# A change to a kernel

A Trainium2 kernel in raw Bass. Each change is traced through the code before it is run; then its result is given, and at the end why.

## The inputs

The reference program's inputs, by name, type and shape:

~~~text
x: float32 [16, 1024, 256]
adj: int32 [16, 1024, 1024]
L0_gnn_Wq: float32 [256, 256]
L0_gnn_bq: float32 [256]
L0_gnn_Wk: float32 [256, 256]
L0_gnn_bk: float32 [256]
L0_gnn_Wv: float32 [256, 256]
L0_gnn_bv: float32 [256]
L0_gnn_Wo: float32 [256, 256]
L0_gnn_bo: float32 [256]
L1_gnn_a_0: float32 [256, 1]
L1_gnn_a_1: float32 [256, 1]
L1_gnn_a_2: float32 [256, 1]
L1_gnn_a_3: float32 [256, 1]
~~~

## The kernel

This version passes the check below. Parts that the changes do not touch are left out, as marked.

~~~python
from contextlib import ExitStack
import concourse.bass as bass
from concourse import mybir
F = mybir.dt.float32
R = mybir.dt.float32r
BF = mybir.dt.bfloat16
I32 = mybir.dt.int32
U8 = mybir.dt.uint8
ALU = mybir.AluOpType
ACT = mybir.ActivationFunctionType
AX = mybir.AxisListType.X
P = 128
B, N, D, H = 16, 1024, 256, 8
HD = D // H
NT = N // P
KT = D // P
HG = P // HD
TILES = H * NT
GROUPS = TILES // HG
QUADS = GROUPS // 4
RING = 3
SLOTS = 8
HALF = 512
HALVES = 2 * NT
SCALE = float(HD) ** -0.5
EPS = 1e-5
BIG = 1e30
SLOPE = 0.2
ROWS = 3 * HD
STK = 3 * HG * 16
def two_graph_layers(nc, x, adj, wq, bq, wk, bk, wv, bv, wo, bo, a_cols, y):
    ctx = ExitStack()
    with ctx:
        def sb(name, shape, dt):
            return ctx.enter_context(nc.sbuf_tensor(name, shape, dt))
        def sem(name):
            return ctx.enter_context(nc.semaphore(name))
        xf = sb("xf", [P, NT, D], F)
# ... lines 39 to 43 left out
        v = sb("v", [P, NT, D], F)
        h1 = sb("h1", [P, NT, D], F)
        ot = h1[:, :, :].rearrange("p a b -> p (a b)").rearrange("p (k n) -> p k n", k=KT)
        hh = sb("hh", [P, KT, N], R)
        hl = sb("hl", [P, KT, N], R)
        hs = sb("hs", [P, 2, KT, P], F)
        ah = sb("ah", [P, 2, KT, P], R)
        al = sb("al", [P, 2, KT, P], R)
        sm = sb("sm", [P, RING, N], F)
        pt = sb("pt", [P, SLOTS, NT, P], F)
        stage = pt[:, 0:4, :, :].rearrange("p (s c) m n -> p s c (m n)", s=2).bitcast(R)
        wqh, wql = sb("wqh", [P, KT, D], R), sb("wql", [P, KT, D], R)
        wkh, wkl = sb("wkh", [P, KT, D], R), sb("wkl", [P, KT, D], R)
        wvh, wvl = sb("wvh", [P, KT, D], R), sb("wvl", [P, KT, D], R)
        wot = sb("wot", [P, KT, D], F)
        scratch = sb("scratch", [P, 2, HALF], F)
        rb = scratch[:, 0, :]
        rt = scratch[:, 1, :]
        adj_gen = scratch[:, :, :].rearrange("p a b -> p (a b)").bitcast(I32)
        eq = sb("eq", [P, N], U8)
        hg_a = sb("hg_a", [P, KT, P], F)
        bvb = sb("bvb", [P, D], F)
        bob = sb("bob", [P, D], F)
        bqc, bqs, bkc = sb("bqc", [P, KT], F), sb("bqs", [P, KT], F), sb("bkc", [P, KT], F)
        acol = sb("acol", [P, 4, KT], F)
        nacol = sb("nacol", [P, 4, KT], F)
        ident = sb("ident", [P, P], F)
        ones = sb("ones", [P, 1], F)
        mhalf = sb("mhalf", [P, NT], F)
        st = sb("st", [P, NT, 6], F)
        mv = sb("mv", [P, NT, 2], F)
        vpe = sb("vpe", [P, NT], F)
        rstd = sb("rstd", [P, NT], F)
        st1 = sb("st1", [P, NT, 6], F)
        mv1 = sb("mv1", [P, NT, 2], F)
        vpe1 = sb("vpe1", [P, NT], F)
        rstd1 = sb("rstd1", [P, NT], F)
        mn = sb("mn", [P, TILES], F)
        den = sb("den", [P, TILES], F)
        rden = sb("rden", [P, TILES], F)
        mn1 = sb("mn1", [P, NT], F)
        mnl1 = sb("mnl1", [P, NT], F)
        den1 = sb("den1", [P, NT], F)
# ... lines 87 to 91 left out
        ps = [ctx.enter_context(nc.psum_tensor(f"ps{i}", [P, N], F)) for i in range(2)]
        pT = [ctx.enter_context(nc.psum_tensor(f"pT{i}", [P, HALF], F)) for i in range(2)]
        pO = [ctx.enter_context(nc.psum_tensor(f"pO{i}", [P, HALF], F)) for i in range(2)]
# ... lines 95 to 99 left out
        w_l = sem("w_l")
        xf_in = sem("xf_in")
        x1_in = sem("x1_in")
        adj_in = [sem("adj_in0"), sem("adj_in1")]
        x1_bo = sem("x1_bo")
        mask_made = sem("mask_made")
        adj_most = sem("adj_most")
        f_stats, f_aggr, f_rstd, f_hn = sem("f_stats"), sem("f_aggr"), sem("f_rstd"), sem("f_hn")
        f_eps = sem("f_eps")
        f_tr, f_h, f_l = sem("f_tr"), sem("f_h"), sem("f_l")
        qk_mm, qk_h, qk_l = sem("qk_mm"), sem("qk_h"), sem("qk_l")
        stacked = [sem("stacked0"), sem("stacked1")]
        v_mm, v_made = sem("v_mm"), sem("v_made")
        flag_most, flag_f = sem("flag_most"), sem("flag_f")
        flag_mm, flag_made = sem("flag_mm"), sem("flag_made")
        s_mm, masked, exped = sem("s_mm"), sem("masked"), sem("exped")
        tr = [sem("tr0"), sem("tr1")]
        pt_made = [sem("pt_made0"), sem("pt_made1")]
        av = sem("av")
        r_rec, r_rows, r_tr, r_copied, normed = (sem(s) for s in (
            "r_rec", "r_rows", "r_tr", "r_copied", "normed"))
# ... lines 121 to 139 left out
        GC = 3 * 3 + 3
        x_t = x.rearrange("b (t p) d -> b p t d", p=P)
        y_t = y.rearrange("b (t p) d -> b t p d", p=P)
        adj_t = adj.rearrange("b (t p) m -> b t p m", p=P)
        def settle(eng):
            eng.sem_inc(settled, 1)
        block = ctx.enter_context(nc.Block())
        @block.sync
        def _(sp):
# ... lines 149 to 153 left out
            with nc.allow_non_contiguous_dma(reason="256 values each, once"):
                sp.dma_start(bqc[:, :], bq.rearrange("(t p) -> p t", p=P)).then_inc(w_in, 16)
                sp.dma_start(bkc[:, :], bk.rearrange("(t p) -> p t", p=P)).then_inc(w_in, 16)
                for k in range(4):
                    sp.dma_start(acol[:, k, :], a_cols[k].rearrange("(t p) o -> p (t o)", p=P)).then_inc(w_in, 16)
            def load_xf(fb):
                sp.wait_ge(f_tr, KT * fb)
                sp.dma_start(xf[:, :, :], x_t[fb]).then_inc(xf_in, 16)
            def load_adj(fb, i):
                if i >= 2:
                    sp.wait_ge(mask_made, HALVES * fb + i - 1)
                    sp.wait_ge(adj_most, HALVES * fb + i - 1)
                else:
                    sp.wait_ge(mask_made, HALVES * fb)
                    sp.wait_ge(adj_most, HALVES * fb)
                c = i % 2
                sp.dma_start(adj_half[:, c, :],
                             adj_t[fb, i // 2][:, c * HALF:(c + 1) * HALF]).then_inc(adj_in[c], 16)
            def stacks(fb):
                sp.wait_ge(s_mm, TILES * fb)
                for q in range(4):
                    dst = (ks, qs)[q % 2]
                    parts = ((0, 1, 0), (0, 0, 1))[q % 2]
                    sp.wait_ge(qk_h, 4 * fb + q + 1)
                    sp.wait_ge(qk_l, 4 * fb + q + 1)
                    for h in range(HG):
                        for row, part in enumerate(parts):
                            sp.dma_start(dst[HD * row:HD * (row + 1), HG * (q // 2) + h, :].bitcast(F),
                                         stage[HD * h:HD * (h + 1), q % 2, part, :].bitcast(F)
                                         ).then_inc(stacked[q % 2], 16)
            def general_adj(b, general, t):
                with sp.If(general > 0):
                    sp.wait_ge(g_sel, 3 * (NT * b + t))
                    sp.dma_start(adj_gen, adj_t[b, t]).then_inc(g_adj, 16)
                with sp.If(general < 1):
                    sp.sem_inc(g_adj, 16)
            def graph(b, more):
                sp.wait_ge(y_out, 16 * NT * b)
                sp.dma_start(x1[:, :, :], x_t[b]).then_inc(x1_in, 16)
                if more:
                    load_xf(b + 1)
                    stacks(b + 1)
                    load_adj(b + 1, 0)
                    load_adj(b + 1, 1)
                sp.wait_ge(flag_made, b + 1)
                settle(sp)
                general = sp.value_load(flag[0:1, 0:1], min_val=0, max_val=1)
                sp.wait_ge(normed, QUADS * (b + 1))
                settle(sp)
                general_adj(b, general, 0)
                general_adj(b, general, 1)
                for t in range(NT):
                    if more and t < NT - 1:
                        load_adj(b + 1, 2 * t + 2)
                        load_adj(b + 1, 2 * t + 3)
                    if t + 2 < NT:
                        general_adj(b, general, t + 2)
                    if t:
                        sp.wait_ge(y_made, NT * b + t)
                        sp.dma_start(y_t[b, t - 1], x1[:, t - 1, :]).then_inc(y_out, 16)
                sp.wait_ge(y_made, NT * b + NT)
                sp.dma_start(y_t[b, NT - 1], x1[:, NT - 1, :]).then_inc(y_out, 16)
# ... lines 216 to 228 left out
        def _(pool):
            nc.gpsimd.memset(ident[:, :], 0.0).then_inc(consts, 1)
            pool.wait_ge(consts, 1)
            nc.gpsimd.affine_select(out=ident[:, :], in_=ident[:, :], compare_op=ALU.not_equal, fill=1.0, base=0,
                                    pattern=[[-1, P]], channel_multiplier=1).then_inc(consts, 1)
            nc.gpsimd.memset(ones[:, :], 1.0).then_inc(consts, 1)
            nc.gpsimd.memset(mhalf[:, :], -0.5).then_inc(consts, 1)
            pool.wait_ge(consts, 4)
            def masks(fb, after_layer1):
                for i in range(HALVES):
                    t, c = i // 2, i % 2
                    pool.wait_ge(adj_in[c], 16 * (NT * fb + t + 1))
                    if after_layer1:
                        pool.wait_ge(l_masked, NT * fb - NT + t + 1)
                    settle(pool)
                    nc.gpsimd.tensor_scalar(bias[:, t, c * HALF:(c + 1) * HALF], adj_half[:, c, :],
                                            0.0, BIG, ALU.is_equal, ALU.mult).then_inc(mask_made, 1)
            def graph(b, more):
                pool.wait_ge(x1_in, 16 * (b + 1))
                nc.gpsimd.tensor_tensor(x1[:, :, :], x1[:, :, :],
                                        bob[:, None, :].to_broadcast([P, NT, D]), ALU.add).then_inc(x1_bo, 1)
                if more:
                    pool.wait_ge(f_eps, b + 2)
                    nc.gpsimd.tensor_tensor(rstd[:, :], vpe[:, :], mhalf[:, :], ALU.pow).then_inc(f_rstd, 1)
                pool.wait_ge(l_eps, b + 1)
                nc.gpsimd.tensor_tensor(rstd1[:, :], vpe1[:, :], mhalf[:, :], ALU.pow).then_inc(l_rstd, 1)
                if more:
                    masks(b + 1, True)
            pool.wait_ge(f_eps, 1)
            nc.gpsimd.tensor_tensor(rstd[:, :], vpe[:, :], mhalf[:, :], ALU.pow).then_inc(f_rstd, 1)
            masks(0, False)
            graph(0, True)
            with pool.Fori(1, B - 1) as b:
                graph(b, True)
            graph(B - 1, False)
        @block.scalar
        def _(act):
            for i, (dst, scale) in enumerate(((wqh, -SCALE), (wkh, 1.0), (wvh, 1.0))):
                act.wait_ge(w_tr, i + 1)
                nc.scalar.activation(dst[:, :, :].rearrange("p a b -> p (a b)"), (pO[0], pO[1], pT[0])[i][:, :],
                                     ACT.Copy, scale=scale).then_inc(w_h, 1)
            def front(fb, relu_h1):
                for k in range(KT):
                    act.wait_ge(f_tr, KT * fb + k + 1)
                    nc.scalar.activation(hh[:, k, :], ps[k][:, :], ACT.Relu).then_inc(f_h, 1)
                for q in range(4):
                    act.wait_ge(qk_mm, 4 * fb + q + 1)
                    if q < 2:
                        act.wait_ge(av, GROUPS * fb)
                    else:
                        act.wait_ge(stacked[q % 2], STK * (2 * fb + 1))
                    nc.scalar.activation(stage[:, q % 2, 0, :], ps[q % 2][:, :], ACT.Identity,
                                         bias=(bkc, bqs)[q % 2][:, q // 2:q // 2 + 1]).then_inc(qk_h, 1)
                    if q == 1:
                        relu_h1()
            def layer0(b):
                def exp(t):
                    act.wait_ge(masked, TILES * b + t + 1)
                    nc.scalar.activation(sm[:, t % RING, :], sm[:, t % RING, :], ACT.Exp, scale=-1.0,
                                         bias=mn[:, t:t + 1], accum_out=den[:, t:t + 1]).then_inc(exped, 1)
                def copy(t):
                    act.wait_ge(tr[0], TILES * b + t + 1)
                    if t >= SLOTS:
                        act.wait_ge(av, GROUPS * b + (t - SLOTS) // HG + 1)
                    else:
                        act.wait_ge(pv, NT * b)
                        act.wait_ge(stacked[0], 2 * STK * (b + 1))
                        act.wait_ge(stacked[1], 2 * STK * (b + 1))
                    nc.scalar.copy(pt[:, t % SLOTS, 0:NT // 2, :], pT[0][:, :].rearrange("p (m n) -> p m n", n=P)
                                   ).then_inc(pt_made[0], 1)
                def rows(quad):
                    act.wait_ge(r_tr, QUADS * b + quad + 1)
                    act.wait_ge(normed, QUADS * b + quad)
                    nc.scalar.copy(rt, pO[(quad + 1) % 2][:, :]).then_inc(r_copied, 1)
                exp(0)
                for t in range(TILES):
                    if t + 1 < TILES:
                        exp(t + 1)
                    copy(t)
                    if t and t % 16 == 0:
                        rows(t // 16 - 1)
                rows(QUADS - 1)
            def layer1(b, fronts):
                for k in range(KT):
                    act.wait_ge(l_tr, KT * b + k + 1)
                    nc.scalar.copy(hh[:, k, :], ps[k][:, :]).then_inc(l_h, 1)
                def scaled(t):
                    act.wait_ge(a_sum, NT * b + t + 1)
                    if t >= 2:
                        act.wait_ge(e_ready, NT * b + t - 1)
                    for k in range(KT):
                        last = nc.scalar.activation(ah[:, t % 2, k, :], hs[:, t % 2, k, :], ACT.Copy,
                                                    scale=nacol[:, 0, k:k + 1])
                    last.then_inc(a_h, 1)
                scaled(0)
                scaled(1)
                scaled(2)
                for t in range(NT):
                    act.wait_ge(leaky, NT * b + t + 1)
                    nc.scalar.activation(sm[:, t % RING, :], sm[:, t % RING, :], ACT.Exp, scale=-1.0,
                                         bias=mnl1[:, t:t + 1], accum_out=den1[:, t:t + 1]).then_inc(l_exp, 1)
                    if t + 3 < NT:
                        scaled(t + 3)
                    act.wait_ge(ltr[0], NT * b + t + 1)
                    slot = (SLOTS // 2 + t) % SLOTS
                    if slot < 4:
                        act.wait_ge(stacked[0], 2 * STK * fronts)
                        act.wait_ge(stacked[1], 2 * STK * fronts)
                    nc.scalar.copy(pt[:, slot, 0:NT // 2, :], pT[0][:, :].rearrange("p (m n) -> p m n", n=P)
                                   ).then_inc(lpt[0], 1)
            def relu_h1(b):
                for c in range(2):
                    act.wait_ge(l_hn, b + 1)
                    part = h1[:, c * NT // 2:(c + 1) * NT // 2, :]
                    nc.scalar.activation(part, part, ACT.Relu).then_inc(l_relu, 1)
            def graph(b, more):
                layer0(b)
                if more:
                    front(b + 1, lambda: relu_h1(b))
                else:
                    relu_h1(b)
                layer1(b, b + 2 if more else B)
            act.wait_ge(bqs_made, 2)
            front(0, lambda: None)
            graph(0, True)
            with act.Fori(1, B - 1) as b:
# ... lines 355 to 357 left out
        def _(dve):
            dve.wait_ge(w_in, 16 * 12)
            nc.vector.tensor_scalar(bqs[:, :], bqc[:, :], -SCALE, None, ALU.mult).then_inc(bqs_made, 1)
            nc.vector.tensor_scalar(nacol[:, :, :], acol[:, :, :], -1.0, None, ALU.mult).then_inc(bqs_made, 1)
            dve.wait_ge(bqs_made, 2)
            for i, (dst, h, scale) in enumerate(((wql, wqh, -SCALE), (wkl, wkh, 1.0), (wvl, wvh, 1.0))):
                dve.wait_ge(w_h, i + 1)
                nc.vector.scalar_tensor_tensor(
                    out=dst[:, :, :].rearrange("p a b -> p (a b)"), in0=(pO[0], pO[1], pT[0])[i][:, :], scalar=scale,
                    in1=h[:, :, :].rearrange("p a b -> p (a b)").bitcast(F), op0=ALU.mult,
                    op1=ALU.subtract).then_inc(w_l, 1)
            dve.wait_ge(w_tr, 4)
            nc.vector.tensor_copy(wot[:, :, :].rearrange("p a b -> p (a b)"), pT[1][:, :]).then_inc(w_l, 1)
            def front_stats(fb):
                dve.wait_ge(xf_in, 16 * (fb + 1))
                for t in range(NT):
                    last = nc.vector.bn_stats(st[:, t, :], xf[:, t, :])
                last.then_inc(f_stats, 1)
                dve.wait_ge(f_stats, fb + 1)
                settle(dve)
                for t in range(NT):
                    last = nc.vector.bn_aggr(mv[:, t, :], st[:, t, :])
                last.then_inc(f_aggr, 1)
                dve.wait_ge(f_aggr, fb + 1)
                nc.vector.tensor_scalar(vpe[:, :], mv[:, :, 1], EPS, None, ALU.add).then_inc(f_eps, 1)
            def front_norm(fb):
                dve.wait_ge(f_rstd, fb + 1)
                for t in range(NT):
                    last = nc.vector.tensor_scalar(xf[:, t, :], xf[:, t, :], mv[:, t, 0:1], rstd[:, t:t + 1],
                                                   ALU.subtract, ALU.mult)
                last.then_inc(f_hn, 1)
            def front_parts(fb):
                for k in range(KT):
                    dve.wait_ge(f_h, KT * fb + k + 1)
                    nc.vector.scalar_tensor_tensor(out=hl[:, k, :], in0=ps[k][:, :], scalar=0.0,
                                                   in1=hh[:, k, :].bitcast(F), op0=ALU.max,
                                                   op1=ALU.subtract).then_inc(f_l, 1)
            def front(fb, norm_h1):
                for q in range(4):
                    dve.wait_ge(qk_h, 4 * fb + q + 1)
                    nc.vector.scalar_tensor_tensor(
                        out=stage[:, q % 2, 1, :], in0=ps[q % 2][:, :],
                        scalar=(bkc, bqs)[q % 2][:, q // 2:q // 2 + 1], in1=stage[:, q % 2, 0, :].bitcast(F),
                        op0=ALU.add, op1=ALU.subtract).then_inc(qk_l, 1)
                    if q == 0:
                        norm_h1()
                    if q == 1:
                        for t in range(NT):
                            dve.wait_ge(v_mm, NT * fb + t + 1)
                            nc.vector.tensor_tensor(v[:, t, :], pO[t % 2][:, 0:D], bvb[:, :],
                                                    ALU.add).then_inc(v_made, 1)
            def most_half(fb, i):
                dve.wait_ge(adj_in[i % 2], 16 * (NT * fb + i // 2 + 1))
                nc.vector.tensor_reduce(most[:, i:i + 1], adj_half[:, i % 2, :], AX, ALU.max,
                                        apply_absolute_value=True).then_inc(adj_most, 1)
            def flag_rows(fb):
                dve.wait_ge(adj_most, HALVES * (fb + 1))
                nc.vector.tensor_reduce(most_all[:, :], most[:, :], AX, ALU.max).then_inc(flag_most, 1)
                dve.wait_ge(flag_most, fb + 1)
                nc.vector.tensor_scalar(flagf[:, :], most_all[:, :], 1.5, None, ALU.is_gt).then_inc(flag_f, 1)
            def mask(b, t):
                node = t // HG % NT
                dve.wait_ge(s_mm, TILES * b + t + 1)
                dve.wait_ge(mask_made, HALVES * b + 2 * node + 2)
                if t >= RING:
                    dve.wait_ge(tr[1], TILES * b + t - RING + 1)
                else:
                    dve.wait_ge(ltr[1], NT * b)
                settle(dve)
                nc.vector.tensor_tensor_reduce(
                    out=sm[:, t % RING, :], in0=ps[t % 2][:, :], in1=bias[:, node, :], scale=1.0, scalar=3e38,
                    op0=ALU.add, op1=ALU.min, accum_out=mn[:, t:t + 1]).then_inc(masked, 1)
            def layer0(b, more):
                dve.wait_ge(flag_mm, b + 1)
                nc.vector.tensor_scalar(flag[:, :], pO[1][0:1, 0:1], 1.0, None, ALU.min).then_inc(flag_made, 1)
                def copy(t):
                    dve.wait_ge(tr[1], TILES * b + t + 1)
                    if t >= SLOTS:
                        dve.wait_ge(av, GROUPS * b + (t - SLOTS) // HG + 1)
                    else:
                        dve.wait_ge(pv, NT * b)
                        dve.wait_ge(stacked[0], 2 * STK * (b + 1))
                        dve.wait_ge(stacked[1], 2 * STK * (b + 1))
                    nc.vector.tensor_copy(pt[:, t % SLOTS, NT // 2:, :],
                                          pT[1][:, :].rearrange("p (m n) -> p m n", n=P)).then_inc(pt_made[1], 1)
                def rows(quad):
                    cols = slice(16 * quad, 16 * quad + 16)
                    dve.wait_ge(exped, TILES * b + 16 * quad + 16)
                    nc.vector.reciprocal(rden[:, cols], den[:, cols]).then_inc(r_rec, 1)
                    dve.wait_ge(r_rec, QUADS * b + quad + 1)
                    dve.wait_ge(r_tr, QUADS * b + quad)
                    nc.vector.scalar_tensor_tensor(
                        out=rb.rearrange("p (c w) -> p c w", w=HD),
                        in0=mn[:, cols].rearrange("p (c o) -> p c o", o=1).to_broadcast([P, 16, HD]), scalar=BIG / 10,
                        in1=rden[:, cols].rearrange("p (c o) -> p c o", o=1).to_broadcast([P, 16, HD]),
                        op0=ALU.is_lt, op1=ALU.mult).then_inc(r_rows, 1)
                def norm(quad):
                    dve.wait_ge(r_copied, QUADS * b + quad + 1)
                    dve.wait_ge(av, GROUPS * b + 4 * quad + 4)
                    if quad == 0:
                        dve.wait_ge(pv, NT * b)
                    nc.vector.tensor_tensor(ot[:, quad // 2, HALF * (quad % 2):HALF * (quad % 2 + 1)],
                                            pO[quad % 2][:, :], rt, ALU.mult).then_inc(normed, 1)
                for t in range(TILES):
                    if t + 2 < TILES:
                        mask(b, t + 2)
                    copy(t)
                    if t % 16 == 15:
                        rows(t // 16)
                    if t > 16 and t % 16 == 4:
                        norm(t // 16 - 1)
                    if more and t == 42:
                        front_stats(b + 1)
                    if more and t == 46:
                        front_norm(b + 1)
                norm(QUADS - 1)
            def output(b):
                dve.wait_ge(x1_bo, b + 1)
                for t in range(NT):
                    dve.wait_ge(o_mm, NT * b + t + 1)
                    nc.vector.tensor_tensor(x1[:, t, :], pT[t % 2][:, 0:D], x1[:, t, :], ALU.add).then_inc(x1_made, 1)
                    if t:
                        dve.wait_ge(x1_made, NT * b + t)
                        nc.vector.bn_stats(st1[:, t - 1, :], x1[:, t - 1, :])
                dve.wait_ge(x1_made, NT * b + NT)
                nc.vector.bn_stats(st1[:, NT - 1, :], x1[:, NT - 1, :]).then_inc(l_stats, 1)
                dve.wait_ge(l_stats, b + 1)
                settle(dve)
                for t in range(NT):
                    last = nc.vector.bn_aggr(mv1[:, t, :], st1[:, t, :])
                last.then_inc(l_aggr, 1)
                dve.wait_ge(l_aggr, b + 1)
                nc.vector.tensor_scalar(vpe1[:, :], mv1[:, :, 1], EPS, None, ALU.add).then_inc(l_eps, 1)
            def norm_h1(b):
                dve.wait_ge(l_rstd, b + 1)
                dve.wait_ge(o_mm, NT * (b + 1))
                for t in range(NT):
                    last = nc.vector.tensor_scalar(h1[:, t, :], x1[:, t, :], mv1[:, t, 0:1], rstd1[:, t:t + 1],
                                                   ALU.subtract, ALU.mult)
                last.then_inc(l_hn, 1)
            def layer1(b, fronts, more, general):
                for k in range(KT):
                    dve.wait_ge(l_h, KT * b + k + 1)
                    nc.vector.tensor_tensor(hl[:, k, :], ps[k][:, :], hh[:, k, :].bitcast(F),
                                            ALU.subtract).then_inc(l_l, 1)
                dve.wait_ge(l_l, KT * (b + 1))
                def whole(t):
                    if t >= 2:
                        dve.wait_ge(a_h, NT * b + t - 1)
                        dve.wait_ge(a_l, NT * b + t - 1)
                    cols = slice(t * P, (t + 1) * P)
                    nc.vector.tensor_tensor(hs[:, t % 2, :, :], hh[:, :, cols].bitcast(F),
                                            hl[:, :, cols].bitcast(F), ALU.add).then_inc(a_sum, 1)
                def scaled(t):
                    dve.wait_ge(a_h, NT * b + t + 1)
                    if t >= 2:
                        dve.wait_ge(e_ready, NT * b + t - 1)
                    for k in range(KT):
                        last = nc.vector.scalar_tensor_tensor(
                            out=al[:, t % 2, k, :], in0=hs[:, t % 2, k, :], scalar=nacol[:, 0, k:k + 1],
                            in1=ah[:, t % 2, k, :].bitcast(F), op0=ALU.mult, op1=ALU.subtract)
                    last.then_inc(a_l, 1)
                def select(t):
                    with dve.If(general > 0):
                        n = [GC * (NT * b + t)]
                        def link(ins):
                            n[0] = n[0] + 1
                            ins.then_inc(g_chain, 1)
                            dve.wait_ge(g_chain, n[0])
                            settle(dve)
# ... lines 528 to 530 left out
                        for k in range(1, 4):
# ... lines 532 to 541 left out
                            if k < 3:
                                nc.vector.copy_predicated(ps[t % 2][:, HALF:N], eq[:, HALF:N],
                                                          pO[1][:, :]).then_inc(g_sel, 1)
                                dve.wait_ge(g_sel, 3 * (NT * b + t) + k)
                            else:
# ... lines 547 to 558 left out
                def edge_mask(t):
# ... lines 560 to 565 left out
                    nc.vector.tensor_tensor_reduce(
                        out=sm[:, t % RING, :], in0=ps[t % 2][:, :], in1=bias[:, t, :], scale=1.0, scalar=3e38,
                        op0=ALU.add, op1=ALU.min, accum_out=mn1[:, t:t + 1]).then_inc(l_masked, 1)
                    dve.wait_ge(l_masked, NT * b + t + 1)
                    nc.vector.scalar_tensor_tensor(out=mnl1[:, t:t + 1], in0=mn1[:, t:t + 1], scalar=SLOPE,
                                                   in1=mn1[:, t:t + 1], op0=ALU.mult, op1=ALU.min)
                    nc.vector.scalar_tensor_tensor(out=sm[:, t % RING, :], in0=sm[:, t % RING, :], scalar=SLOPE,
                                                   in1=sm[:, t % RING, :], op0=ALU.mult,
                                                   op1=ALU.min).then_inc(leaky, 1)
                def most_tile(t):
                    most_half(b + 1, 2 * t)
                    most_half(b + 1, 2 * t + 1)
                def copy(t):
                    dve.wait_ge(ltr[1], NT * b + t + 1)
                    slot = (SLOTS // 2 + t) % SLOTS
                    if slot < 4:
                        dve.wait_ge(stacked[0], 2 * STK * fronts)
                        dve.wait_ge(stacked[1], 2 * STK * fronts)
                    nc.vector.tensor_copy(pt[:, slot, NT // 2:, :],
                                          pT[1][:, :].rearrange("p (m n) -> p m n", n=P)).then_inc(lpt[1], 1)
                def result(t):
                    dve.wait_ge(l_exp, NT * b + t + 1)
                    nc.vector.reciprocal(rden1[:, t:t + 1], den1[:, t:t + 1]).then_inc(l_rec, 1)
                    dve.wait_ge(l_rec, NT * b + t + 1)
                    dve.wait_ge(pv, NT * b + t + 1)
                    nc.vector.scalar_tensor_tensor(out=x1[:, t, :], in0=pO[t % 2][:, 0:D], scalar=rden1[:, t:t + 1],
                                                   in1=x1[:, t, :], op0=ALU.mult, op1=ALU.add).then_inc(y_made, 1)
                whole(0)
                whole(1)
# ... lines 595 to 622 left out
                if more:
                    flag_rows(b + 1)
            def graph(b, more):
                layer0(b, more)
                if more:
                    front_parts(b + 1)
                output(b)
                if more:
                    front(b + 1, lambda: norm_h1(b))
                else:
                    norm_h1(b)
                dve.wait_ge(flag_made, b + 1)
                settle(dve)
                general = dve.value_load(flag[0:1, 0:1], min_val=0, max_val=1)
                layer1(b, b + 2 if more else B, more, general)
            front_stats(0)
            front_norm(0)
            for i in range(HALVES):
                most_half(0, i)
            flag_rows(0)
            front_parts(0)
            front(0, lambda: None)
            mask(0, 0)
            mask(0, 1)
            graph(0, True)
            with dve.Fori(1, B - 1) as b:
                graph(b, True)
            graph(B - 1, False)
        @block.tensor
        def _(pe):
            pe.wait_ge(w_in, 16 * 12)
# ... lines 654 to 660 left out
            def split_product(out, lhs, rhs, start, stop):
                terms = ((lhs[0], rhs[0]), (lhs[0], rhs[1]), (lhs[1], rhs[0]))
                for i, (a, c) in enumerate(terms):
                    last = nc.tensor.matmul(out, a, c, start=start and i == 0, stop=stop and i == len(terms) - 1)
                return last
            def transpose_h(src, b, done):
                for k in range(KT):
                    for t in range(NT):
                        last = nc.tensor.transpose(ps[k][:, t * P:(t + 1) * P], src[:, t, k * P:(k + 1) * P],
                                                   ident[:, :])
                    last.then_inc(done, 1)
            def front_transposes(fb):
                pe.wait_ge(f_hn, fb + 1)
                pe.wait_ge(masked, TILES * fb)
                transpose_h(xf, fb, f_tr)
            def front(fb):
                def qk(q):
                    wh, wl = ((wkh, wkl), (wqh, wql))[q % 2]
                    pe.wait_ge(f_l, KT * (fb + 1))
                    if q >= 2:
                        pe.wait_ge(qk_l, 4 * fb + q - 1)
                    o = slice((q // 2) * P, (q // 2 + 1) * P)
                    for c in range(2):
                        n = slice(c * HALF, (c + 1) * HALF)
                        for k in range(KT):
                            last = split_product(ps[q % 2][:, n], (wh[:, k, o], wl[:, k, o]),
                                                 (hh[:, k, n], hl[:, k, n]), k == 0, k == KT - 1)
                    last.then_inc(qk_mm, 1)
                def value(t):
                    if t >= 2:
                        pe.wait_ge(v_made, NT * fb + t - 1)
                    else:
                        pe.wait_ge(normed, QUADS * fb)
                        pe.wait_ge(r_copied, QUADS * fb)
                    n = slice(t * P, (t + 1) * P)
                    for k in range(KT):
                        last = split_product(pO[t % 2][:, 0:D], (hh[:, k, n], hl[:, k, n]),
                                             (wvh[:, k, :], wvl[:, k, :]), k == 0, k == KT - 1)
                    last.then_inc(v_mm, 1)
                qk(0)
                qk(1)
                for t in range(NT):
                    value(t)
                qk(2)
                qk(3)
            def scores(b, t):
                hg, node, h = t // (HG * NT), t // HG % NT, t % HG
                head = HG * hg + h
                if t % (HG * NT) == 0:
                    pe.wait_ge(stacked[0], STK * (2 * b + hg + 1))
                    pe.wait_ge(stacked[1], STK * (2 * b + hg + 1))
                if t >= 2:
                    pe.wait_ge(masked, TILES * b + t - 1)
                else:
                    pe.wait_ge(l_masked, NT * b)
                    pe.wait_ge(qk_l, 4 * (b + 1))
                for c in range(2):
                    last = nc.tensor.matmul(ps[t % 2][:, c * HALF:(c + 1) * HALF],
                                            qs[:, head, node * P:(node + 1) * P],
                                            ks[:, head, c * HALF:(c + 1) * HALF], start=True, stop=True)
                last.then_inc(s_mm, 1)
            def layer0(b):
                pe.wait_ge(y_made, NT * b)
                pe.wait_ge(v_made, NT * (b + 1))
                pe.wait_ge(flag_f, b + 1)
                nc.tensor.matmul(pO[1][0:1, 0:1], flagf[:, :], ones[:, :], start=True, stop=True).then_inc(flag_mm, 1)
                def transposes(t):
                    pe.wait_ge(exped, TILES * b + t + 1)
                    for c in range(2):
                        pe.wait_ge(pt_made[c], TILES * b + t)
                        if t == 0:
                            pe.wait_ge(lpt[c], NT * b)
                        for j in range(4):
                            m = 4 * c + j
                            last = nc.tensor.transpose(pT[c][:, j * P:(j + 1) * P],
                                                       sm[:, t % RING, m * P:(m + 1) * P], ident[:, :])
                        last.then_inc(tr[c], 1)
                def values(g, part):
                    hg, quad = g // NT, g // 4
                    if part == 0:
# ... lines 741 to 752 left out
                    if part == 3:
                        last.then_inc(av, 1)
                def rows(quad):
                    pe.wait_ge(r_rows, QUADS * b + quad + 1)
                    pe.wait_ge(normed, QUADS * b + quad)
                    pe.wait_ge(flag_made, b + 1)
                    for j in range(4):
                        last = nc.tensor.transpose(pO[(quad + 1) % 2][:, j * P:(j + 1) * P], rb[:, j * P:(j + 1) * P],
                                                   ident[:, :])
                    last.then_inc(r_tr, 1)
# ... lines 763 to 773 left out
            def output(b):
                pe.wait_ge(normed, QUADS * (b + 1))
                for t in range(NT):
                    if t < 2:
                        pe.wait_ge(pt_made[t], TILES * (b + 1))
                    else:
                        pe.wait_ge(x1_made, NT * b + t - 1)
                    for k in range(KT):
                        last = nc.tensor.matmul(pT[t % 2][:, 0:D], ot[:, k, t * P:(t + 1) * P], wot[:, k, :],
                                                start=(k == 0), stop=(k == KT - 1))
                    last.then_inc(o_mm, 1)
            def layer1(b, fronts, more, general):
                pe.wait_ge(l_relu, 2 * (b + 1))
                pe.wait_ge(masked, TILES * (b + 1))
                pe.wait_ge(qk_l, 4 * fronts)
                transpose_h(h1, b, l_tr)
                def edges(t):
                    pe.wait_ge(a_l, NT * b + t + 1)
                    if t >= 2:
                        pe.wait_ge(l_masked, NT * b + t - 1)
                    def first():
                        for c in range(2):
                            n = slice(c * HALF, (c + 1) * HALF)
                            for k in range(KT):
                                last = split_product(ps[t % 2][:, n], (ah[:, t % 2, k, :], al[:, t % 2, k, :]),
                                                     (hh[:, k, n], hl[:, k, n]), k == 0, k == KT - 1)
                        return last
                    with pe.If(general > 0):
                        first().then_inc(g_e, 1)
                        pe.wait_ge(v_made, NT * fronts)
                        pe.wait_ge(y_made, NT * b + max(t - 3, 0))
                        for kind in range(1, 4):
                            pe.wait_ge(g_a, 3 * (NT * b + t) + kind)
                            if kind > 1:
                                pe.wait_ge(g_sel, 3 * (NT * b + t) + kind - 1)
                            for c in range(2):
                                n = slice(c * HALF, (c + 1) * HALF)
                                for k in range(KT):
                                    for part in (hh, hl):
                                        last = nc.tensor.matmul(pO[c][:, :], hg_a[:, k, :],
                                                                part[:, k, n].bitcast(F),
                                                                start=(k == 0 and part is hh),
                                                                stop=(k == KT - 1 and part is hl))
                            last.then_inc(g_e, 1)
                        pe.wait_ge(g_sel, 3 * (NT * b + t) + 3)
                        pe.sem_inc(e_ready, 1)
                    with pe.If(general < 1):
                        first().then_inc(e_ready, 1)
                        pe.sem_inc(g_e, 4)
                def transposes(t):
                    pe.wait_ge(l_exp, NT * b + t + 1)
                    for c in range(2):
                        pe.wait_ge(lpt[c], NT * b + t)
                        if t == 0:
                            pe.wait_ge(x1_made, NT * (b + 1))
                        for j in range(4):
                            m = 4 * c + j
                            last = nc.tensor.transpose(pT[c][:, j * P:(j + 1) * P],
                                                       sm[:, t % RING, m * P:(m + 1) * P], ident[:, :])
                        last.then_inc(ltr[c], 1)
                def values(t):
                    pe.wait_ge(lpt[0], NT * b + t + 1)
                    pe.wait_ge(lpt[1], NT * b + t + 1)
                    if t >= 2:
                        pe.wait_ge(y_made, NT * b + t - 1)
                    else:
                        pe.wait_ge(v_made, NT * fronts)
                    slot = (SLOTS // 2 + t) % SLOTS
                    for m in range(NT):
                        last = nc.tensor.matmul(pO[t % 2][:, 0:D], pt[:, slot, m, :], h1[:, m, :],
                                                start=(m == 0), stop=(m == NT - 1))
                    last.then_inc(pv, 1)
                edges(0)
                edges(1)
                for t in range(NT):
                    if t + 2 < NT:
                        edges(t + 2)
                    transposes(t)
                    if t:
                        values(t - 1)
                if more:
                    scores(b + 1, 0)
                    scores(b + 1, 1)
                values(NT - 1)
            def graph(b, more):
                layer0(b)
                if more:
                    front_transposes(b + 1)
                output(b)
                if more:
                    front(b + 1)
                pe.wait_ge(flag_made, b + 1)
                settle(pe)
                general = pe.value_load(flag[0:1, 0:1], min_val=0, max_val=1)
                layer1(b, b + 2 if more else B, more, general)
# ... lines 869 to 877 left out
_INS = ["x", "adj", "L0_gnn_Wq", "L0_gnn_bq", "L0_gnn_Wk", "L0_gnn_bk", "L0_gnn_Wv", "L0_gnn_bv",
        "L0_gnn_Wo", "L0_gnn_bo", "L1_gnn_a_0", "L1_gnn_a_1", "L1_gnn_a_2", "L1_gnn_a_3"]
def kernel(**inputs):
# ... lines 881 to 886 left out
    for name in _INS:
        a = _np.ascontiguousarray(inputs[name])
        arrays[f"in_{name}_dram"] = a
        args.append(nc.dram_tensor(f"in_{name}_dram", a.shape, _mybir.dt.from_np(a.dtype), kind="ExternalInput").ap())
    out = nc.dram_tensor("out_0_dram", (B, N, D), F, kind="ExternalOutput").ap()
# ... lines 892 to 895 left out
~~~

## The check

Each version is built for the chip and then run in the instruction-level simulator with its race detector on. The run must end, and the outputs must be finite and agree with the reference within bounds. A version can fail by a data race, a semaphore race, a deadlock, NaN or inf, wrong values, a read of memory that it has not written, or a refusal by the build. The simulator fills memory that was never written with NaN and refuses most reads of bytes that still belong to an earlier tile. The race detector takes semaphore waits and drains, with what follows from them, as order. Queue order serves between TensorE's matmuls and transposes, except in the row-tile case below; on another engine it does not order a compute instruction's write after an earlier compute instruction's read, whatever the distance. It also counts as data races, when nothing orders them, two engines on one PSUM bank and 32-partition quadrant, reads included; two matmuls from different row tiles of one tiling mode into one bank and quadrant; and two Pool instructions in which different Q7 cores both read or both write the same 16 partitions, the cores being counted from each operand's start partition. A wait on an engine's compute instruction covers its earlier compute instructions. Most reads of SBUF or PSUM bytes last written under another tensor's name are refused, padding included.

## Change 1, to the kernel above

~~~diff
--- before.py
+++ after.py
@@ -51,7 +51,7 @@
         al = sb("al", [P, 2, KT, P], R)
         sm = sb("sm", [P, RING, N], F)
         pt = sb("pt", [P, SLOTS, NT, P], F)
-        stage = pt[:, 0:4, :, :].rearrange("p (s c) m n -> p s c (m n)", s=2).bitcast(R)
+        stage = pt[:, :, :, :].rearrange("p (q c) m n -> p q c (m n)", q=4).bitcast(R)
         wqh, wql = sb("wqh", [P, KT, D], R), sb("wql", [P, KT, D], R)
         wkh, wkl = sb("wkh", [P, KT, D], R), sb("wkl", [P, KT, D], R)
         wvh, wvl = sb("wvh", [P, KT, D], R), sb("wvl", [P, KT, D], R)
@@ -74,6 +74,7 @@
         mv = sb("mv", [P, NT, 2], F)
         vpe = sb("vpe", [P, NT], F)
         rstd = sb("rstd", [P, NT], F)
+        nmean = sb("nmean", [P, NT], F)
         st1 = sb("st1", [P, NT, 6], F)
         mv1 = sb("mv1", [P, NT, 2], F)
         vpe1 = sb("vpe1", [P, NT], F)
@@ -179,7 +180,7 @@
                     for h in range(HG):
                         for row, part in enumerate(parts):
                             sp.dma_start(dst[HD * row:HD * (row + 1), HG * (q // 2) + h, :].bitcast(F),
-                                         stage[HD * h:HD * (h + 1), q % 2, part, :].bitcast(F)
+                                         stage[HD * h:HD * (h + 1), q, part, :].bitcast(F)
                                          ).then_inc(stacked[q % 2], 16)
             def general_adj(b, general, t):
                 with sp.If(general > 0):
@@ -243,19 +244,28 @@
                     settle(pool)
                     nc.gpsimd.tensor_scalar(bias[:, t, c * HALF:(c + 1) * HALF], adj_half[:, c, :],
                                             0.0, BIG, ALU.is_equal, ALU.mult).then_inc(mask_made, 1)
+            def front_norm(fb):
+                pool.wait_ge(f_eps, fb + 1)
+                settle(pool)
+                nc.gpsimd.tensor_scalar(nmean[:, :], mv[:, :, 0], -1.0, None, ALU.mult).then_inc(f_rstd, 1)
+                nc.gpsimd.tensor_tensor(rstd[:, :], vpe[:, :], mhalf[:, :], ALU.pow).then_inc(f_rstd, 1)
+                pool.wait_ge(f_rstd, 2 * (fb + 1))
+                settle(pool)
+                for t in range(NT):
+                    last = nc.gpsimd.tensor_scalar(xf[:, t, :], xf[:, t, :], nmean[:, t:t + 1], rstd[:, t:t + 1],
+                                                   ALU.add, ALU.mult)
+                last.then_inc(f_hn, 1)
             def graph(b, more):
                 pool.wait_ge(x1_in, 16 * (b + 1))
                 nc.gpsimd.tensor_tensor(x1[:, :, :], x1[:, :, :],
                                         bob[:, None, :].to_broadcast([P, NT, D]), ALU.add).then_inc(x1_bo, 1)
                 if more:
-                    pool.wait_ge(f_eps, b + 2)
-                    nc.gpsimd.tensor_tensor(rstd[:, :], vpe[:, :], mhalf[:, :], ALU.pow).then_inc(f_rstd, 1)
+                    front_norm(b + 1)
                 pool.wait_ge(l_eps, b + 1)
                 nc.gpsimd.tensor_tensor(rstd1[:, :], vpe1[:, :], mhalf[:, :], ALU.pow).then_inc(l_rstd, 1)
                 if more:
                     masks(b + 1, True)
-            pool.wait_ge(f_eps, 1)
-            nc.gpsimd.tensor_tensor(rstd[:, :], vpe[:, :], mhalf[:, :], ALU.pow).then_inc(f_rstd, 1)
+            front_norm(0)
             masks(0, False)
             graph(0, True)
             with pool.Fori(1, B - 1) as b:
@@ -273,11 +283,8 @@
                     nc.scalar.activation(hh[:, k, :], ps[k][:, :], ACT.Relu).then_inc(f_h, 1)
                 for q in range(4):
                     act.wait_ge(qk_mm, 4 * fb + q + 1)
-                    if q < 2:
-                        act.wait_ge(av, GROUPS * fb)
-                    else:
-                        act.wait_ge(stacked[q % 2], STK * (2 * fb + 1))
-                    nc.scalar.activation(stage[:, q % 2, 0, :], ps[q % 2][:, :], ACT.Identity,
+                    act.wait_ge(av, GROUPS * fb)
+                    nc.scalar.activation(stage[:, q, 0, :], ps[q % 2][:, :], ACT.Identity,
                                          bias=(bkc, bqs)[q % 2][:, q // 2:q // 2 + 1]).then_inc(qk_h, 1)
                     if q == 1:
                         relu_h1()
@@ -330,11 +337,10 @@
                     if t + 3 < NT:
                         scaled(t + 3)
                     act.wait_ge(ltr[0], NT * b + t + 1)
-                    slot = (SLOTS // 2 + t) % SLOTS
-                    if slot < 4:
-                        act.wait_ge(stacked[0], 2 * STK * fronts)
-                        act.wait_ge(stacked[1], 2 * STK * fronts)
-                    nc.scalar.copy(pt[:, slot, 0:NT // 2, :], pT[0][:, :].rearrange("p (m n) -> p m n", n=P)
+                    if t % 4 == 0:
+                        act.wait_ge(stacked[0], STK * (2 * fronts - 1 + t // 4))
+                        act.wait_ge(stacked[1], STK * (2 * fronts - 1 + t // 4))
+                    nc.scalar.copy(pt[:, t, 0:NT // 2, :], pT[0][:, :].rearrange("p (m n) -> p m n", n=P)
                                    ).then_inc(lpt[0], 1)
             def relu_h1(b):
                 for c in range(2):
@@ -368,24 +374,18 @@
                     op1=ALU.subtract).then_inc(w_l, 1)
             dve.wait_ge(w_tr, 4)
             nc.vector.tensor_copy(wot[:, :, :].rearrange("p a b -> p (a b)"), pT[1][:, :]).then_inc(w_l, 1)
-            def front_stats(fb):
-                dve.wait_ge(xf_in, 16 * (fb + 1))
-                for t in range(NT):
-                    last = nc.vector.bn_stats(st[:, t, :], xf[:, t, :])
-                last.then_inc(f_stats, 1)
-                dve.wait_ge(f_stats, fb + 1)
+            def front_stats(fb, t):
+                if t == 0:
+                    dve.wait_ge(xf_in, 16 * (fb + 1))
+                nc.vector.bn_stats(st[:, t, :], xf[:, t, :]).then_inc(f_stats, 1)
+            def front_aggregate(fb):
+                dve.wait_ge(f_stats, NT * (fb + 1))
                 settle(dve)
                 for t in range(NT):
                     last = nc.vector.bn_aggr(mv[:, t, :], st[:, t, :])
                 last.then_inc(f_aggr, 1)
                 dve.wait_ge(f_aggr, fb + 1)
                 nc.vector.tensor_scalar(vpe[:, :], mv[:, :, 1], EPS, None, ALU.add).then_inc(f_eps, 1)
-            def front_norm(fb):
-                dve.wait_ge(f_rstd, fb + 1)
-                for t in range(NT):
-                    last = nc.vector.tensor_scalar(xf[:, t, :], xf[:, t, :], mv[:, t, 0:1], rstd[:, t:t + 1],
-                                                   ALU.subtract, ALU.mult)
-                last.then_inc(f_hn, 1)
             def front_parts(fb):
                 for k in range(KT):
                     dve.wait_ge(f_h, KT * fb + k + 1)
@@ -396,8 +396,8 @@
                 for q in range(4):
                     dve.wait_ge(qk_h, 4 * fb + q + 1)
                     nc.vector.scalar_tensor_tensor(
-                        out=stage[:, q % 2, 1, :], in0=ps[q % 2][:, :],
-                        scalar=(bkc, bqs)[q % 2][:, q // 2:q // 2 + 1], in1=stage[:, q % 2, 0, :].bitcast(F),
+                        out=stage[:, q, 1, :], in0=ps[q % 2][:, :],
+                        scalar=(bkc, bqs)[q % 2][:, q // 2:q // 2 + 1], in1=stage[:, q, 0, :].bitcast(F),
                         op0=ALU.add, op1=ALU.subtract).then_inc(qk_l, 1)
                     if q == 0:
                         norm_h1()
@@ -466,10 +466,10 @@
                         rows(t // 16)
                     if t > 16 and t % 16 == 4:
                         norm(t // 16 - 1)
-                    if more and t == 42:
-                        front_stats(b + 1)
-                    if more and t == 46:
-                        front_norm(b + 1)
+                    if more and 22 <= t < 22 + NT:
+                        front_stats(b + 1, t - 22)
+                    if more and t == 22 + NT:
+                        front_aggregate(b + 1)
                 norm(QUADS - 1)
             def output(b):
                 dve.wait_ge(x1_bo, b + 1)
@@ -577,11 +577,10 @@
                     most_half(b + 1, 2 * t + 1)
                 def copy(t):
                     dve.wait_ge(ltr[1], NT * b + t + 1)
-                    slot = (SLOTS // 2 + t) % SLOTS
-                    if slot < 4:
-                        dve.wait_ge(stacked[0], 2 * STK * fronts)
-                        dve.wait_ge(stacked[1], 2 * STK * fronts)
-                    nc.vector.tensor_copy(pt[:, slot, NT // 2:, :],
+                    if t % 4 == 0:
+                        dve.wait_ge(stacked[0], STK * (2 * fronts - 1 + t // 4))
+                        dve.wait_ge(stacked[1], STK * (2 * fronts - 1 + t // 4))
+                    nc.vector.tensor_copy(pt[:, t, NT // 2:, :],
                                           pT[1][:, :].rearrange("p (m n) -> p m n", n=P)).then_inc(lpt[1], 1)
                 def result(t):
                     dve.wait_ge(l_exp, NT * b + t + 1)
@@ -635,8 +634,9 @@
                 settle(dve)
                 general = dve.value_load(flag[0:1, 0:1], min_val=0, max_val=1)
                 layer1(b, b + 2 if more else B, more, general)
-            front_stats(0)
-            front_norm(0)
+            for t in range(NT):
+                front_stats(0, t)
+            front_aggregate(0)
             for i in range(HALVES):
                 most_half(0, i)
             flag_rows(0)
@@ -838,9 +838,8 @@
                         pe.wait_ge(y_made, NT * b + t - 1)
                     else:
                         pe.wait_ge(v_made, NT * fronts)
-                    slot = (SLOTS // 2 + t) % SLOTS
                     for m in range(NT):
-                        last = nc.tensor.matmul(pO[t % 2][:, 0:D], pt[:, slot, m, :], h1[:, m, :],
+                        last = nc.tensor.matmul(pO[t % 2][:, 0:D], pt[:, t, m, :], h1[:, m, :],
                                                 start=(m == 0), stop=(m == NT - 1))
                     last.then_inc(pv, 1)
                 edges(0)
~~~

### Trace

1. The hunks in order.
 - `stage` now views all 8 slots of `pt` as `[P, 4, 2, 1024]`, so `stage[:, q, c]` is slot 2q+c. It viewed slots 0–3 before.
 - New tensor `nmean` `[P, 8]` F.
 - `stacks` reads `stage[..., q, part, :]`; the increments stay on `stacked[q % 2]`.
 - Pool gains `front_norm` (`nmean`, `rstd`, `xf`). `f_rstd` counts 2 per graph, and `f_hn` moves to Pool.
 - ScalarE `front`: all q wait `av`, the `stacked` wait for q >= 2 is gone, and `stage[:, q, 0, :]` is written.
 - ScalarE `layer1`: slot t, waiting on `stacked` at t = 0 and t = 4.
 - VectorE: `front_stats` is one tile per call, `front_aggregate` is split out, and `front_norm` is removed.
 - VectorE `front`: indices q.
 - VectorE `layer0`: statistics at t = 22..29, aggregation at 30.
 - VectorE `layer1` copy: slot t, waits as on ScalarE.
 - VectorE prologue follows the new helpers.
 - TensorE `values` of layer 1 reads `pt[:, t, m, :]`.

2. Shapes of `stage`. `pt` is [128, 8, 8, 128]. "(q c)" with q=4 gives c=2, and (m n) is 1024. The DMA source `stage[HD*h:HD*(h+1), q, part, :]` is 32 partitions by 1024 values, matching `dst[HD*row:..., head, :]` as before. q=3, part=1 is slot 7, in bounds. `nmean` adds 32 bytes of data per partition; the growth is small and the whole total cannot be formed from the printed lines.

3. `stage` writes against old uses of `pt`. In `front(b+1)`, `act.wait_ge(av, GROUPS * fb)` asks for 16(b+1), meaning every layer 0 value product of graph b has read `pt`. Layer 1 of graph b-1 read the slots earlier; layer 0 copies of graph b waited `pv >= NT*b` before overwriting them. The VectorE half follows through `qk_h`. For fb=0 nothing has been read yet. These writes are ordered.

4. Does the layer 0 copy overwrite `stage` too early? For t < 8 both engines wait `stacked[0]` and `stacked[1]` at `2 * STK * (b + 1)`. STK = 3·4·16 = 192, and each q issues HG·3 = 12 DMAs of 16, so 192 per q. The two q of each parity make 384 per graph. The wait is the full sum of everything issued up to that front, so no increment is left over to substitute for another. This closes.

5. Pool normalisation. Is `mv` complete at `nmean`? `pool.wait_ge(f_eps, fb + 1)` waits on the `vpe` instruction, which follows `dve.wait_ge(f_aggr, fb + 1)`, so the `bn_aggr` results are there. `xf` is overwritten only after the `bn_stats` reads, covered by `f_stats >= 8(fb+1)` before aggregation. `nmean` and `rstd` are then awaited by `pool.wait_ge(f_rstd, 2 * (fb + 1))`: values 2, 4, ..., 32, with exactly two increments per graph. Both are Pool increments awaited in full. All operands start at partition 0, so each core stays on its own 16 partitions. Every operand is in SBUF, which Pool needs, and the arithmetic is (x - mean)·rstd.
 Next graph: `mv`, `vpe`, `st` are rewritten after `xf_in`, whose load waits `f_tr`, which follows TensorE's wait on `f_hn`. `nmean` is rewritten after `f_eps`, further along the same chain. These close.

6. Does moving the statistics to t = 22 deadlock? `front_stats(b+1, 0)` waits `xf_in` 16(b+2). SP reaches `load_xf(b+1)` after `y_out` of the previous graph and `f_tr` of the current front, neither of which needs this graph's layer 0. Pool reaches `front_norm(b+1)` after `x1_in`, which SP loads just before. Then TensorE's `front_transposes` waits `f_hn`. No cycle appears. At t = 29 the eighth tile is done and t = 30 aggregates: f_stats goes 8, 16, ..., matching `NT * (fb + 1)`.

7. The removed wait. Before, `act.wait_ge(stacked[q % 2], STK * (2 * fb + 1))` stood ahead of the q = 2 and q = 3 stage writes. It protected the reused stage half, which is now a separate slot. Did it also order something else? SP issues the q = 2 DMAs after `sp.wait_ge(qk_h, 4 * fb + q + 1)`, which is incremented by the ScalarE instruction behind that wait. So formerly the 12 DMAs of q = 0 had all landed before any DMA of q = 2 was issued, and the same held for 1 and 3.

8. With the wait gone, trace q = 2 for fb = 0. TensorE `qk(2)` waits `qk_l >= 1`, and the ScalarE write waits `qk_mm >= 3` and `av >= 0`. VectorE waits `qk_h >= 3` and increments `qk_l`. SP waits `qk_h >= 3`, `qk_l >= 3`, then issues 12 DMAs incrementing `stacked[0]`. No wait in this chain names `stacked`. SP has only issued the q = 0 DMAs. So 24 DMAs may be in flight on `stacked[0]` at once.

9. Who waits at the intermediate value? `scores(b, 0)`: `pe.wait_ge(stacked[0], STK * (2 * b + hg + 1))`. For b=0, hg=0 that is 192, out of 384. The same holds for `stacked[1]`. Layer 1 copies at t = 0 wait `STK * (2 * fronts - 1)`; for b=0, fronts=2, that is 576 of 768. Can the q = 2 DMAs supply part of the 192? Say some engines have finished their share of q = 0 and already added increments for q = 2, while another engine still moves q = 0 data: the count can reach 192 and the wait passes while some rows of `ks` are still landing.

10. Does SP queue order save it? The Trainium skill's DMA page states that completion is not FIFO per issuing engine and that two DMAs in flight sharing one semaphore can pass a wait before the earlier one has landed. The 32-partition transfers are split over several engines, each finishing independently. Nothing else orders q = 0 landing: `s_mm`, `qk_h`, `qk_l` and `settle` do not observe it. The question stays open in the code, hence a fault: the wait can be met by different increments.

11. Consequences. `qs`/`ks` for heads 0–3 may be read by the score matmuls while being written, and layer 1's copy to slots 0–3 may overwrite `stage` while q = 0 or q = 1 DMAs still read it. At t = 4 the wait is `STK * 2 * fronts`, the full total, so slots 4–7 are safe.

12. Remaining places. Layer 1 `values(t)` reads slot t, which both copies write after `ltr`, with `lpt` awaited; t = 0..7 are distinct slots. The TensorE read and the copies agree on the slot. Slots 0–7 were read by layer 0 values before `front(b+1)` wrote `stage` there, and for the last graph `fronts` = B gives 31·192 and 32·192, both reachable; layer 0's `av` there is implied through TensorE's layer 1 order. `layer0`, `layer1` and `values` are partly left out, and nothing printed suggests they wait on `stacked` between q = 0 and q = 2.

13. Weighing. Pool normalisation, slot renumbering and the statistics timing all close. The one fault is the dropped wait: it exists in the first front already, on both `stacked` semaphores, and on every graph. It does not depend on an unlucky timing to be visible as structure: the wait at 192 has 384 unordered increments available. The data races of step 11 are its consequence. Forecast: the check reports a semaphore race on `stacked`, with a data race on `ks`/`qs` or `pt` as the lesser alternative.

Verdict before the run: it fails with a semaphore race (chance of passing: 7 in 100).

### Result

The version failed with a semaphore race.

~~~text
SemaphoreRace: SP (I-146) increments semaphore 124:stacked0 from 192 to 208 and is not ordered after PE (I-7915)'s wait for it >= 192, which can be met by SP (I-118) (incremented it to 16), SP (I-119) (incremented it to 32), SP (I-120) (incremented it to 48), SP (I-121) (incremented it to 64), SP (I-122) (incremented it to 80), SP (I-123) (incremented it to 96), SP (I-124) (incremented it to 112), SP (I-125) (incremented it to 128), SP (I-126) (incremented it to 144), SP (I-127) (incremented it to 160), SP (I-128) (incremented it to 176), SP (I-129) (incremented it to 192) and also by SP (I-119) (incremented it to 32), SP (I-120) (incremented it to 48), SP (I-121) (incremented it to 64), SP (I-122) (incremented it to 80), SP (I-123) (incremented it to 96), SP (I-124) (incremented it to 112), SP (I-125) (incremented it to 128), SP (I-126) (incremented it to 144), SP (I-127) (incremented i
~~~

## Trying a fix

Steps 7 to 10 found this fault. The message is the one step 9 expects: the increment of stacked0 from 192 to 208 by SP (I-146) unordered after PE (I-7915)'s wait for 192. SP itself must await each first batch before issuing q = 2 or 3.

~~~diff
--- before.py
+++ after.py
@@ -178,4 +178,6 @@
                     sp.wait_ge(qk_h, 4 * fb + q + 1)
                     sp.wait_ge(qk_l, 4 * fb + q + 1)
+                    if q >= 2:
+                        sp.wait_ge(stacked[q % 2], STK * (2 * fb + 1))
                     for h in range(HG):
                         for row, part in enumerate(parts):
~~~

At SP's new wait exactly STK * (2 * fb + 1) has been issued on that semaphore, so the later twelve DMAs follow every counted increment; both parities are covered. The next front starts after s_mm, hence after the full totals. SP waits only for its own issued DMAs, so no cycle arises, and the separate stage slots stay. The main risk is a second fault, hidden so far, in the Pool normalisation or in left-out lines. Chance of passing: 88 in 100.

The patched version passed the check.

The pass confirms that SP's new wait closes the reported race for both parities; the patched version was not run on a chip. It cures the fault and gives up the overlap of the q = 2 and q = 3 DMAs with the earlier batch on the same semaphore. "SP itself must await" is too strong: the dropped ScalarE wait in `front` would also order them.

## Why change 1 failed

A wait for a count of DMA increments is safe only if each increment that it does not count is ordered after the wait, or after the increments that it counted. The message applies this rule, and the Trainium skill's DMA page agrees: DMAs in flight sharing a semaphore can satisfy a wait early, as observed on trn2. So a chip could read `ks` or `qs` too early (not run). Before the change, ScalarE's `stacked` wait, passed on through `qk_h`, protected these lines.

The trace in hindsight. The forecast was right, and steps 7 to 10 decided it. One slip does not change it: step 13 speaks of 384 unordered increments, but there are 24 increments of 16, which add up to a count of 384. Step 11 named a second hazard, layer 1 copies overwriting `stage` slots 0–3 at the partial count. The message does not show it. In the patched version SP's wait makes that partial count mean that the q = 0 and q = 1 DMAs have landed. Step 12 leaned on left-out lines for TensorE's order in layer 0. The patched version keeps the Pool normalisation and statistics timing, which supports steps 5 and 6.

To carry over. When a buffer is widened and its reuse wait dropped, check whether that wait also kept two DMA batches on one semaphore apart, and whether any consumer waits for a partial count of that semaphore.
